# A change to a kernel

A Trainium2 kernel in raw Bass. Each change is traced through the code before it is run; then its result is given, and at the end why.

## The inputs

From the reference program:

~~~python
kernel_name = 'mk_gnn_preln_d2_gnn_r8_5fbe4b'
~~~

The reference program's inputs, by name, type and shape:

~~~text
x: float32 [1250, 512]
src: int32 [40000]
dst: int32 [40000]
edge_attr_512: float32 [40000, 512]
L0_gnn_Wm: float32 [512, 512]
L0_gnn_bm: float32 [512]
L0_gnn_Wu: float32 [512, 1024]
L0_gnn_bu: float32 [512]
L0_gnn_gamma: float32 [512]
L0_gnn_beta: float32 [512]
L1_gnn_W1: float32 [512, 1024]
L1_gnn_b1: float32 [1024]
L1_gnn_W2: float32 [1024, 512]
L1_gnn_b2: float32 [512]
L1_gnn_eps: float32 [1]
~~~

## The kernel

This version passes the check below. Parts that the changes do not touch are left out, as marked.

~~~python
from contextlib import ExitStack
import concourse.bass as bass
from concourse import mybir
F32 = mybir.dt.float32
F32R = mybir.dt.float32r
BF16 = mybir.dt.bfloat16
I32 = mybir.dt.int32
U16 = mybir.dt.uint16
ALU = mybir.AluOpType
ACT = mybir.ActivationFunctionType
AX = mybir.AxisListType
P = 128
SUB = 4
SLOTS = 4
HOTS = 2
W = 12
WS = 24
QUAD = 32
EPS = 1e-5
COUNT_MAX = 4096
PREP_OFFS = 12
PREP_KEYS = 19
PREP_ALL = 21
def gnn_kernel(nc, x, src, dst, edge, Wm, bm, Wu, bu, gamma, beta, W1, b1, W2, b2, eps, out):
    N, D = x.shape
    E = edge.shape[0]
    HID = W1.shape[1]
    NT = -(-N // P)
    NP = NT * P
    TAIL = N - (NT - 1) * P
    FC = D // P
    KC = HID // P
    GE = SUB * P
    NG = -(-E // GE)
    ETAIL = E - (NG - 1) * GE
    GP = NG + 1
    HB = NT
    KW = HB * W
    AW = NP + W
    SWD = NP + QUAD
    QS = [(0, 512), (512, 512), (1024, 256)]
    NQ = len(QS)
    ORDER = list(range(4)) + list(range(8, NT)) + list(range(4, 8))
    EARLY = len(ORDER) - 4
    PAUSE = 2
    SLOT = [b if b < EARLY else b + PAUSE for b in range(NT)]
    H1_AT = [4, 5, 7, 9]
    WU_ORDER = list(range(FC, 2 * FC)) + list(range(FC))
    assert ETAIL % 2 == 0 and ETAIL <= GE // 2 and D == GE and FC == 4 and sum(n for _, n in QS) == NP
    assert len(QS) == 3 and QS[2][1] * 2 == 512
    at = [-(-nc.sbuf_base // 64) * 64]
    def place(name, shape, dt, offset=None):
        size = mybir.dt.size(dt)
        for n in shape[1:]:
            size *= n
        if offset is None:
            offset = at[0]
            at[0] += -(-size // 32) * 32
        return nc.alloc_sbuf_tensor_at(name, shape, dt, offset=offset), offset
    X, x_at = place("X", [P, NT, D], F32)
    Hl, _ = place("Hl", [P, NT, D], F32R, x_at)
    Hh, hh_at = place("Hh", [P, NT, D], F32R)
    NW1 = NT - FC
    Wu1T, _ = place("Wu1T", [P, FC, D], F32, hh_at + NW1 * D * 4)
    U, u_at = place("U", [P, NT, D], F32)
    A16, a16_at = place("A16", [P, HB, AW], U16)
    aggT, agg_at = place("aggT", [P, FC, SWD], F32)
    CT, _ = place("CT", [P, FC, D], F32)
    W1s, _ = place("W1s", [P, FC, HID], F32)
# ... lines 70 to 76 left out
    late_temps_at = at[0]
    assert late_temps_at + 7 * GE * 4 <= stream_at + NT * NP * 4 + 3 * D * 4
    at[0] = max(at[0], stream_at + NT * NP * 4 + 3 * D * 4)
    genD, _ = place("genD", [P, SUB, P], F32, stream_at + SUB * D * 4)
    WuN, _ = place("WuN", [P, FC, 2 * D], F32, agg_at)
    Wu2T, _ = place("Wu2T", [P, FC, D], F32, hh_at)
    WmN, _ = place("WmN", [P, FC, D], F32, u_at)
    bmB, _ = place("bmB", [P, FC, P], F32, u_at + 8192)
    AR, _ = place("AR", [P, NT, NP], F32R, stream_at)
    AF, _ = place("AF", [P, NT, NP], F32, stream_at)
    hid, _ = place("hid", [P, KC, NP], F32, stream_at)
    fold, _ = place("fold", [P, HB // 2, NP], U16, stream_at + 7 * NP * 4)
    spare = stream_at + NT * NP * 4
    gammaB, _ = place("gammaB", [P, D], F32, spare)
    betaB, _ = place("betaB", [P, D], F32, spare + 2048)
    b2B, _ = place("b2B", [P, D], F32, spare + 4096)
    W2s, _ = place("W2s", [P, KC, D], F32, a16_at)
    g_tmp = {}
    g_names = ["dst_f", "bigE", "bigA", "valid", "srel", "wrel", "dE", "dA", "hi_f", "lo_f", "key", "tmp"]
    g_places = [u_at + 10240 + n * GE * 4 for n in range(5)] + [hh_at + 8192 + n * GE * 4 for n in range(2)]
    g_places += [late_temps_at + n * GE * 4 for n in range(5)]
    assert len(g_places) == len(g_names) and u_at + 10240 + 5 * GE * 4 <= u_at + NT * D * 4
    for name, where in zip(g_names, g_places):
        g_tmp[name], _ = place("g_" + name, [P, GE], F32, where)
    dst_f, bigE, bigA, valid, srel, wrel, dE, dA, hi_f, lo_f, key, tmpf = g_tmp.values()
    dst_i, _ = place("dst_i", [P, GE], I32, late_temps_at + 5 * GE * 4)
    src_i, _ = place("src_i", [P, GE], I32, late_temps_at + 6 * GE * 4)
    hi_i, _ = place("hi_i", [P, GE], I32, a16_at)
    lo_i, _ = place("lo_i", [P, GE], I32, a16_at + GE * 4)
    ZL = -(-2 * GE * 4 // (AW * 2))
    idx_at = -(-at[0] // 32) * 32
    idxT = {n: place("T_" + n, [P, SUB, GP], F32)[0] for n in ("srel", "key", "lo", "dE", "dA", "hi")}
    iotaF, _ = place("iotaF", [P, P], F32)
    iotaB, _ = place("iotaB", [P, P], BF16)
    ident, _ = place("ident", [P, P], F32)
    pid, _ = place("pid", [P, 1], F32)
    onesF, _ = place("onesF", [P, 1], F32)
    mhalf, _ = place("mhalf", [P, NT], F32)
    buB, buB_at = place("buB", [P, D], F32)
    cbB, _ = place("cbB", [P, D], F32)
    bmC, _ = place("bmC", [P, FC], F32)
    b1C, _ = place("b1C", [P, KC], F32)
    epsC, _ = place("epsC", [P, 1], F32)
    eps1, _ = place("eps1", [P, 1], F32)
    m4, _ = place("m4", [P, 8], F32)
    offs, _ = place("offs", [P, 8], U16)
    offrow, _ = place("offrow", [1, (NG + 1) * 8], U16)
    most, _ = place("most", [P, 1], F32)
    most1_f, _ = place("most1_f", [1, 1], F32)
    most1, _ = place("most1", [1, 1], I32)
    nunc_f, _ = place("nunc_f", [1, 2], F32)
    nunc, _ = place("nunc", [1, 2], I32)
    stats, _ = place("stats", [P, NT, 6], F32)
    mv, _ = place("mv", [P, NT, 2], F32)
    stats2, _ = place("stats2", [P, NT, 6], F32, buB_at)
    mv2, _ = place("mv2", [P, NT, 2], F32)
    ve, _ = place("ve", [P, NT], F32)
    ve2, _ = place("ve2", [P, NT], F32)
    rs, _ = place("rs", [P, NT], F32)
    rs2, _ = place("rs2", [P, NT], F32)
    nb, _ = place("nb", [P, NT], F32)
    degs, _ = place("degs", [P, NT], F32)
    rdeg, _ = place("rdeg", [P, NT], F32)
    has, _ = place("has", [P, NT], F32)
    TB = 3
    Dsum, _ = place("Dsum", [P, NP], F32, idx_at)
    tt = [place(f"tt{i}", [P, D], F32, idx_at + i * 2048)[0] for i in range(TB)]
    h0t = [place(f"h0t{i}", [P, D], F32, a16_at + 20480 + i * 2048)[0] for i in range(2)] + [place("h0t2", [P, D], F32)[0]]
    xt = [place(f"xt{i}", [P, D], F32, a16_at + 16384 + i * 2048)[0] for i in range(2)] + [place("xt2", [P, D], F32)[0]]
    assert a16_at + 20480 + 4096 <= a16_at + HB * AW * 2
    assert at[0] <= nc.sbuf_usable_end, at[0] - nc.sbuf_usable_end
    ctx = ExitStack()
    with ctx:
        ps = ctx.enter_context(nc.psum_tensor("ps", [P, 8, 512], F32))
        def sem(name):
            return ctx.enter_context(nc.semaphore(name))
# ... lines 153 to 161 left out
        ident_ready = sem("ident_ready")
        offs_in = sem("offs_in")
        a_zero = sem("a_zero")
        idxT_mm = sem("idxT_mm")
# ... lines 166 to 250 left out
        block = ctx.enter_context(nc.Block())
        edge_g = edge[0:(NG - 1) * GE, :].rearrange("(g h p j) d -> g p h j d", h=2, p=P, j=2)
        edge_tail = edge[(NG - 1) * GE:E, :].rearrange("(p j) d -> p j d", j=2)
        TP = ETAIL // 2
        VE_AT = NT + 1
        NB_AT = VE_AT + 2
        H0_AT = [15, 15, 16, 17, 18, 19, 20, 21, 22, 23]
        T_AT = [17, 18] + [5 * b + 12 for b in range(2, NT)]
        U_AT = [5 * b + 21 for b in range(NT)]
        HH_AT = [T_AT[b] + 2 for b in range(NW1)] + [U_AT[NT - 1] + 2 + b for b in range(FC)]
        ASIDE = [("product", k) for k in range(FC + 1)] + [("indices", q) for q in range(3, 6)]
        ASIDE = dict(enumerate(ASIDE)) | {T_AT[b]: ("transpose", b) for b in range(NT)} | {U_AT[b]: ("u1", b) for b in range(NT)}
        ASIDE_ORDER = [ASIDE[n] for n in sorted(ASIDE)]
        ASIDE_BANK = {what: 6 + n % 2 for n, what in enumerate(ASIDE_ORDER)}
        assert len(ASIDE) == FC + 4 + 2 * NT and HH_AT[-1] < NG and U_AT[-1] + 1 < NG
        @block.sync
        def _(sp):
            sp.wait_ge(pads_set, 2)
            for t, a in ((dst_i, dst), (src_i, src)):
                sp.dma_start(t[0:NG - 1, :], a[0:(NG - 1) * GE].rearrange("(g e) -> g e", e=GE)).then_inc(idx_in, 16)
                sp.dma_start(t[NG - 1:NG, 0:ETAIL], a[(NG - 1) * GE:E].rearrange("(g e) -> g e", g=1)).then_inc(idx_in, 16)
            sp.dma_start(WuN[:, :, 0:D], Wu[:, 0:D].rearrange("(o p) i -> p o i", p=P)).then_inc(wu1_in, 16)
            sp.dma_start(WmN[:], Wm.rearrange("(m p) i -> p m i", p=P)).then_inc(wm_in, 16)
            sp.wait_ge(pads_set, 3)
            sp.dma_start(X[:, 0:NT - 1, :], x[0:(NT - 1) * P, :].rearrange("(b p) d -> p b d", p=P)).then_inc(x_in, 16)
            sp.dma_start(X[0:TAIL, NT - 1, :], x[(NT - 1) * P:N, :]).then_inc(x_in, 16)
            sp.dma_start(buB[:], bu.rearrange("(a d) -> a d", a=1).broadcast_to([P, D])).then_inc(small_in, 16)
            sp.dma_start(bmC[:], bm.rearrange("(m p) -> p m", p=P), allow_slow_non_contiguous=True).then_inc(small_in, 16)
            sp.dma_start(b1C[:], b1.rearrange("(k p) -> p k", p=P), allow_slow_non_contiguous=True).then_inc(small_in, 16)
            sp.dma_start(epsC[:], eps.rearrange("(a d) -> a d", a=1).broadcast_to([P, 1])).then_inc(small_in, 16)
            for n in range(NG):
                if n >= SLOTS:
                    sp.wait_ge(sums_done, n - SLOTS + 1)
                if n < NG - 1:
                    sp.dma_start(ea[n % SLOTS][:].rearrange("p (h j) d -> p h j d", h=2), edge_g[n]).then_inc(ea_in[n % SLOTS], 16)
                else:
                    sp.dma_start(ea[n % SLOTS][0:TP, 0:2, :], edge_tail).then_inc(ea_in[n % SLOTS], 16)
            sp.dma_start(W1s[:], W1.rearrange("(f p) h -> p f h", p=P)).then_inc(w1_in, 16)
            sp.wait_ge(add_step, NG * SUB)
            sp.wait_ge(sum_step, NG * 2)
            sp.wait_ge(prep, PREP_ALL)
            uncovered = sp.value_load(nunc[0:1, 0:1], min_val=0, max_val=2 * E)
            with sp.If(uncovered > 0):
                with sp.Fori(0, NT) as b:
# ... lines 295 to 302 left out
            for t, a in ((gammaB, gamma), (betaB, beta), (b2B, b2)):
                sp.dma_start(t[:], a.rearrange("(a d) -> a d", a=1).broadcast_to([P, D])).then_inc(late_in, 16)
            def load_x(b):
                if b >= TB:
                    sp.wait_ge(x1_ready, b - TB + 1)
                elif b == 0:
                    sp.wait_ge(conv, NT)
                    sp.wait_ge(fold_step, 1)
                    sp.wait_ge(conv_exact, 1)
                t = ORDER[b]
                rows = P if t < NT - 1 else TAIL
                sp.dma_start(xt[b % TB][0:rows, :], x[t * P:t * P + rows, :]).then_inc(xt_in[b % TB], 16)
            for b in range(TB):
# ... lines 316 to 319 left out
            for b in range(NT):
                rows = P if b < NT - 1 else TAIL
                sp.wait_ge(y_done, b + 1)
                sp.dma_start(out[b * P:b * P + rows, :], U[0:rows, b, :]).then_inc(stored, 16)
            sp.wait_ge(stored, 16 * NT)
        @block.gpsimd
        def _(pool):
            nc.gpsimd.memset(dst_i[:], NP - 1).then_inc(pads_set, 1)
            nc.gpsimd.memset(src_i[:], 0).then_inc(pads_set, 1)
            nc.gpsimd.memset(X[:, NT - 1, :], 0.0).then_inc(pads_set, 1)
# ... lines 330 to 333 left out
            nc.gpsimd.memset(onesF[:], 1.0).then_inc(consts, 1)
            nc.gpsimd.memset(offs[:], 0).then_inc(consts, 1)
            pool.wait_ge(small_in, 64)
            nc.gpsimd.tensor_copy(bmB[:], bmC[:].rearrange("p (m a) -> p m a", a=1).broadcast_to([P, FC, P])).then_inc(bmB_done, 1)
            G = slice(0, NG)
            pool.wait_ge(prep, PREP_KEYS)
            nc.gpsimd.tensor_scalar(valid[G, :], dst_f[G, :], 1.0, None, ALU.add).then_inc(outside_ready, 1)
            pool.wait_ge(outside_ready, 1)
            nc.gpsimd.tensor_tensor(bigE[G, :], valid[G, :], bigE[G, :], ALU.mult).then_inc(outside_ready, 1)
            nc.gpsimd.tensor_tensor(bigA[G, :], valid[G, :], bigA[G, :], ALU.mult).then_inc(outside_ready, 1)
            pool.wait_ge(outside_ready, 3)
            nc.gpsimd.tensor_scalar(dE[G, :], bigE[G, :], 1.0, None, ALU.subtract).then_inc(outside_ready, 1)
            nc.gpsimd.tensor_scalar(dA[G, :], bigA[G, :], 1.0, None, ALU.subtract).then_inc(outside_ready, 1)
            pool.wait_ge(consts, 4)
            pool.wait_ge(ve_ready, 1)
            nc.gpsimd.tensor_tensor(rs[:], ve[:], mhalf[:], ALU.pow).then_inc(rs_ready, 1)
            with pool.Fori(0, NT) as b:
                pool.wait_ge(hi0_ready, b + 1)
                pool.wait_ge(hT_mm, b + 1)
                nc.gpsimd.tensor_tensor(Hl[:, bass.ds(b, 1), :], X[:, bass.ds(b, 1), :], Hh[:, bass.ds(b, 1), :].bitcast(F32),
                                        ALU.subtract).then_inc(low0_ready, 1)
            pool.wait_ge(low0_ready, NT)
            def ahead(b):
                pool.wait_ge(xt_in[b % TB], 16 * (b // TB + 1))
                nc.gpsimd.tensor_tensor(xt[b % TB][:], xt[b % TB][:], betaB[:], ALU.add).then_inc(xb_ready, 1)
                nc.gpsimd.tensor_tensor(h0t[b % TB][:], Hh[:, ORDER[b], :].bitcast(F32), Hl[:, ORDER[b], :].bitcast(F32), ALU.add).then_inc(h0t_ready, 1)
# ... lines 360 to 373 left out
            pool.wait_ge(h1_ready, NT)
            pool.wait_ge(split1, NT)
            with pool.Fori(0, NT) as b:
                t = U[:, bass.ds(b, 1), :]
                nc.gpsimd.tensor_tensor(t, t, b2B[:].rearrange("p (a d) -> p a d", a=1), ALU.add).then_inc(res_step, 1)
                pool.wait_ge(res_step, b * 3 + 1)
                nc.gpsimd.tensor_tensor(t, t, Hh[:, bass.ds(b, 1), :].bitcast(F32), ALU.add).then_inc(res_step, 1)
                pool.wait_ge(res_step, b * 3 + 2)
                nc.gpsimd.tensor_tensor(t, t, Hl[:, bass.ds(b, 1), :].bitcast(F32), ALU.add).then_inc(res_step, 1)
        @block.scalar
        def _(act):
            act.dma_start(WuN[:, :, D:], Wu[:, D:].rearrange("(o p) i -> p o i", p=P)).then_inc(wu2_in, 16)
            def wuT(n):
                k = WU_ORDER[n]
                act.wait_ge(wuT_mm, n + 1)
                nc.scalar.copy(Wu1T[:, k, :] if k < FC else Wu2T[:, k - FC, :], ps[:, 6 + n % 2, :]).then_inc(wuT_done, 1)
            def zero(t, shape, ready):
                nc.scalar.activation(t, iotaF[:, 0:1].rearrange("p (a b) -> p a b", a=1).broadcast_to(shape), ACT.Copy, scale=0.0).then_inc(ready, 1)
            act.wait_ge(consts, 1)
            zero(A16[:, ZL:, :].bitcast(F32), [P, HB - ZL, AW // 2], a_zero)
            for n in range(2 * FC):
                wuT(n)
            zero(aggT[:], [P, FC, SWD], a_zero)
            act.wait_ge(prep, PREP_OFFS)
            act.dma_start(offrow[0:1, 0:NG * 8].rearrange("a (g k) -> a g k", k=8)[:, :, 0:SUB], offs[0:NG, 0:SUB]).then_inc(offs_in, 16)
            act.dma_start(offrow[0:1, 8:].rearrange("a (g k) -> a g k", k=8)[:, :, SUB:], offs[0:NG, SUB:8]).then_inc(offs_in, 16)
            act.wait_ge(prep, PREP_KEYS)
            zero(A16[:, 0:ZL, :].bitcast(F32), [P, ZL, AW // 2], a_zero)
            def source_hots(n):
                h = n % HOTS
                if n >= HOTS:
                    act.wait_ge(counts_done, n - HOTS + 1)
                for j in range(SUB):
                    ins = nc.scalar.activation(square[h][:, j, :], iotaF[:], ACT.Square, bias=idxT["lo"][:, j, n:n + 1], scale=-1.0)
                ins.then_inc(square_ready, 1)
                act.wait_ge(square_ready, n + 1)
                nc.scalar.activation(oneS[h][:], square[h][:], ACT.Relu, bias=onesF[:, 0:1], scale=-1.0).then_inc(hotA_ready, 1)
            def packed_copy(n):
                act.wait_ge(sums_done, n + 1)
                if n >= HOTS:
                    act.wait_ge(turned, n - HOTS + 1)
                nc.scalar.copy(packed_sums[n % HOTS][:], ps[:, n % 2, 0:D // 2]).then_inc(packed_out, 1)
            def h0(b):
                nc.scalar.activation(X[:, b, :], X[:, b, :], ACT.Relu, bias=nb[:, b:b + 1], scale=rs[:, b:b + 1]).then_inc(h0_ready, 1)
            def transposed_h0(b):
                act.wait_ge(hT_mm, b + 1)
                nc.scalar.copy(U[:, b, :], ps[:, ASIDE_BANK["transpose", b], :]).then_inc(hT_done, 1)
            def high_h0(b):
                act.wait_ge(h0_ready, b + 1)
                if b >= NW1:
                    act.wait_ge(u1_mm, NT)
                nc.scalar.copy(Hh[:, b, :], X[:, b, :]).then_inc(hi0_ready, 1)
            def product_out(k):
                act.wait_ge(ct_mm, k + 1)
                nc.scalar.copy(CT[:, k, :], ps[:, ASIDE_BANK["product", k], :]).then_inc(ct_done, 1)
            def indices_out(q, name):
                act.wait_ge(idxT_mm, q + 1)
                nc.scalar.copy(idxT[name][:, :, 0:NG], ps[:, ASIDE_BANK["indices", q], 0:SUB * GP].rearrange("p (j g) -> p j g", j=SUB)[:, :, 0:NG]).then_inc(idxT_out, 1)
            act.wait_ge(consts, 5)
            act.wait_ge(idxT_done, 3)
            for n in range(HOTS):
                source_hots(n)
            for n in range(NG):
# ... lines 437 to 439 left out
                if n - 1 in ASIDE:
                    kind, k = ASIDE[n - 1]
                    if kind == "product" and k < FC:
                        product_out(k)
                    elif kind == "indices":
                        indices_out(k, ("hi", "dE", "dA")[k - 3])
                    elif kind == "transpose":
# ... lines 447 to 457 left out
            for b in range(NT):
                if b == 7:
                    act.wait_ge(dsum_ready, 1)
                nc.scalar.copy(AR[:, b, :], A16[:, b, 0:NP]).then_inc(conv, 1)
            act.wait_ge(most_ready, 2)
            large = act.value_load(most1[0:1, 0:1], min_val=0, max_val=E + P)
            act.wait_ge(conv, NT)
            with act.If(large > COUNT_MAX):
                act.wait_ge(spec_mm, 1)
                for c in range(NT):
                    ins = nc.scalar.copy(AF[:, c, :], A16[:, c, 0:NP])
                ins.then_inc(conv_exact, 1)
            with act.Else():
                nc.scalar.sem_inc(conv_exact, 1)
            def gelu(b):
                act.wait_ge(t_ready, b + 1)
                nc.scalar.activation(tt[b % TB][:], tt[b % TB][:], ACT.Gelu).then_inc(g_ready, 1)
            def h1(b):
                t = ORDER[b]
                act.wait_ge(nb2_ready, b + 1)
                act.wait_ge(h0t_ready, b + 1)
                act.wait_ge(ab_mm, b + 1)
                nc.scalar.activation(X[:, t, :], U[:, t, :], ACT.Relu, bias=nb[:, b:b + 1], scale=rs2[:, b:b + 1]).then_inc(h1_ready, 1)
            def h1_high(b):
                act.wait_ge(h1_ready, b + 1)
                nc.scalar.copy(Hh[:, ORDER[b], :], X[:, ORDER[b], :]).then_inc(hi1_ready, 1)
            def h1T(b):
                t = ORDER[b]
                act.wait_ge(h1T_mm, b + 1)
                act.wait_ge(c_mm, b + 1)
                nc.scalar.activation(aggT[:, :, t * P:(t + 1) * P], ps[:, 6 + b % 2, :].rearrange("p (f n) -> p f n", f=FC),
                                     ACT.Copy, scale=eps1[:, 0:1]).then_inc(h1T_done, 1)
# ... lines 490 to 494 left out
            act.wait_ge(rst_mm, 4)
            def hidden(start, cols, n):
                for k in range(KC):
                    act.wait_ge(hid_mm, n * KC + k + 1)
                    nc.scalar.activation(hid[:, k, bass.ds(start, cols)], ps[:, k % 4, 0:cols], ACT.Relu,
                                         bias=b1C[:, k:k + 1]).then_inc(hid_done, 1)
            with act.Fori(0, NQ - 1) as q:
                hidden(q * 512, 512, q)
            hidden(QS[-1][0], N - QS[-1][0], NQ - 1)
        @block.vector
        def _(dve):
            V = nc.vector
            count = [0]
            def step(ins):
                count[0] += 1
                ins.then_inc(prep, 1)
                dve.wait_ge(prep, count[0])
            V.memset(ps[:, 0:2, 0:D // 2], 0.0).then_inc(banks_zero, 1)
            dve.wait_ge(consts, 2)
            V.tensor_scalar(ident[:], iotaF[:], pid[:, 0:1], None, ALU.is_equal).then_inc(ident_ready, 1)
            dve.wait_ge(idx_in, 64)
            G = slice(0, NG)
            def tiles(t, n=SUB):
                return t[G, :].rearrange("g (j p) -> g j p", j=n)
            def least(first, n):
                return m4[G, first:first + n].rearrange("g (j a) -> g j a", a=1).broadcast_to([NG, n, GE // n])
            step(V.tensor_copy(dst_f[G, :], dst_i[G, :]))
            step(V.tensor_reduce(m4[G, 0:SUB], tiles(dst_f), AX.X, ALU.min))
            step(V.tensor_reduce(m4[G, SUB:SUB + 2], m4[G, 0:SUB].rearrange("g (h j) -> g h j", h=2), AX.X, ALU.min))
            dve.wait_ge(consts, 6)
            step(V.tensor_copy(offs[G, 0:SUB + 2], m4[G, 0:SUB + 2]))
            step(V.tensor_tensor(tiles(wrel), tiles(dst_f), least(0, SUB), ALU.subtract))
            step(V.tensor_tensor(tiles(srel, 2), tiles(dst_f, 2), least(SUB, 2), ALU.subtract))
            step(V.tensor_scalar(valid[G, :], dst_f[G, :], float(N), None, ALU.is_lt))
            step(V.scalar_tensor_tensor(bigE[G, :], srel[G, :], float(WS), valid[G, :], ALU.is_ge, ALU.mult))
            step(V.scalar_tensor_tensor(bigA[G, :], wrel[G, :], float(W), valid[G, :], ALU.is_ge, ALU.mult))
            step(V.scalar_tensor_tensor(tmpf[G, :], bigE[G, :], 1.0, bigA[G, :], ALU.mult, ALU.add))
            step(V.tensor_reduce(m4[G, 6:7], tmpf[G, :], AX.X, ALU.add))
            step(V.tensor_copy(offs[G, 6:7], m4[G, 6:7]))
            assert count[0] == PREP_OFFS
            step(V.tensor_scalar(hi_i[G, :], src_i[G, :], 7, None, ALU.logical_shift_right))
            step(V.tensor_scalar(lo_i[G, :], src_i[G, :], P - 1, None, ALU.bitwise_and))
            step(V.tensor_copy(hi_f[G, :], hi_i[G, :]))
            step(V.tensor_copy(lo_f[G, :], lo_i[G, :]))
            step(V.scalar_tensor_tensor(key[G, :], hi_f[G, :], float(W), wrel[G, :], ALU.mult, ALU.add))
            step(V.tensor_scalar(tmpf[G, :], wrel[G, :], float(W), 4096.0, ALU.is_ge, ALU.mult))
            step(V.tensor_tensor(key[G, :], key[G, :], tmpf[G, :], ALU.add))
            assert count[0] == PREP_KEYS
            for q, name in enumerate(("srel", "key", "lo")):
                dve.wait_ge(idxT_mm, q + 1)
                V.tensor_copy(idxT[name][:, :, 0:NG], ps[:, q, 0:SUB * GP].rearrange("p (j g) -> p j g", j=SUB)[:, :, 0:NG]).then_inc(idxT_done, 1)
            def sums_hots(n):
                if n >= HOTS:
                    dve.wait_ge(sums_done, n - HOTS + 1)
                n1 = idxT["srel"][:, :, n:n + 1].broadcast_to([P, SUB, WS])
                V.tensor_tensor(oneD[n % HOTS][:], iotaF[:, 0:WS].rearrange("p (a n) -> p a n", a=1).broadcast_to([P, SUB, WS]), n1,
                                ALU.is_equal).then_inc(hotD_ready, 1)
            def counts_hots(n):
                if n >= HOTS:
                    dve.wait_ge(counts_done, n - HOTS + 1)
                n1 = idxT["key"][:, :, n:n + 1].broadcast_to([P, SUB, KW])
                V.tensor_tensor(oneK[n % HOTS][:], iotaF[:, 0:KW].rearrange("p (a n) -> p a n", a=1).broadcast_to([P, SUB, KW]), n1,
                                ALU.is_equal).then_inc(hotK_ready, 1)
            def offsets(n, first, end):
                _, loaded = nc.values_load_multi_w_load_instructions(
                    offrow[0:1, n * 8 + first:n * 8 + end], engines=(mybir.EngineType.DVE,), min_val=0, max_val=NP - 1,
                    skip_runtime_bounds_check_because="each is the least of indices of nodes")
                return loaded
            def add_counts(n, j, first):
                cols = A16[:, :, bass.ds(first, W)]
                if j == 0:
                    dve.wait_ge(counts_done, n + 1)
                if n > 0 or j > 0:
                    dve.wait_ge(add_step, n * SUB + j)
                V.tensor_tensor(cols, ps[:, 4 + n % 2, j * KW:(j + 1) * KW].rearrange("p (h w) -> p h w", w=W), cols, ALU.add).then_inc(add_step, 1)
            def add_sums_of(n, half, first):
                cols = aggT[:, :, bass.ds(first, WS)]
                if half == 0:
                    dve.wait_ge(turned, n + 1)
                if n > 0 or half > 0:
                    dve.wait_ge(sum_step, n * 2 + half)
                sums = ps[:, 2 + n % 2, 0:D // 2].rearrange("p (f q) -> p f q", f=FC)[:, :, half * QUAD:half * QUAD + WS]
                V.tensor_tensor(cols, sums, cols, ALU.add).then_inc(sum_step, 1)
            def bias_out():
                dve.wait_ge(ct_mm, FC + 1)
                V.tensor_copy(cbB[:], ps[:, ASIDE_BANK["product", FC], :]).then_inc(cb_done, 1)
            def u1(b):
                dve.wait_ge(u1_mm, b + 1)
                V.tensor_tensor(U[:, b, :], ps[:, ASIDE_BANK["u1", b], :], buB[:], ALU.add).then_inc(u1_done, 1)
            dve.wait_ge(idxT_done, 3)
            for n in range(HOTS):
                sums_hots(n)
                counts_hots(n)
            dve.wait_ge(offs_in, 32)
            step(V.tensor_reduce(nunc_f[0:1, 0:1], offrow[0:1, 8:].rearrange("a (g k) -> a k g", k=8)[:, 6, :], AX.X, ALU.add))
            step(V.tensor_copy(nunc[0:1, 0:1], nunc_f[0:1, 0:1]))
            assert count[0] == PREP_ALL
            dve.wait_ge(a_zero, 3)
            dve.wait_ge(x_in, 32)
            dve.wait_ge(small_in, 64)
            for n in range(NG):
                first = offsets(n, 0, SUB + 2 if n > 0 else SUB)
                add_counts(n, 0, first[0])
                if n + HOTS < NG:
                    sums_hots(n + HOTS)
                add_counts(n, 1, first[1])
                if n + HOTS < NG:
                    counts_hots(n + HOTS)
                add_counts(n, 2, first[2])
                if n > 0:
                    add_sums_of(n - 1, 0, first[SUB])
                add_counts(n, 3, first[3])
                if n > 0:
                    add_sums_of(n - 1, 1, first[SUB + 1])
                if n < NT:
                    V.bn_stats(stats[:, n, :], X[:, n, :]).then_inc(ln0, 1)
                elif n == NT:
                    dve.wait_ge(ln0, NT)
                    for b in range(NT):
                        V.bn_aggr(mv[:, b, :], stats[:, b, :]).then_inc(ln0, 1)
                elif n == VE_AT:
                    dve.wait_ge(ln0, 2 * NT)
                    V.tensor_scalar(ve[:], mv[:, :, 1], EPS, None, ALU.add).then_inc(ve_ready, 1)
                elif n == NB_AT:
                    dve.wait_ge(rs_ready, 1)
                    V.scalar_tensor_tensor(nb[:], mv[:, :, 0], -1.0, rs[:], ALU.mult, ALU.mult).then_inc(nb_ready, 1)
                if n - 1 in ASIDE:
                    kind, k = ASIDE[n - 1]
                    if kind == "product" and k == FC:
                        bias_out()
                    elif kind == "u1":
                        u1(k)
            first = offsets(NG, SUB, SUB + 2)
            for half in range(2):
                add_sums_of(NG - 1, half, first[half])
            dve.wait_ge(add_step, NG * SUB)
            dve.wait_ge(sum_step, NG * 2)
            uncovered = dve.value_load(nunc[0:1, 0:1], min_val=0, max_val=2 * E)
            with dve.If(uncovered > 0):
                with dve.Fori(0, NT) as b:
                    with dve.Fori(0, NG) as g:
                        dve.wait_ge(gen_mm, b * NG + g + 1)
                        for j in range(SUB):
                            last = V.tensor_scalar(genD[:, j, :], iotaF[:], idxT["dE"][:, j, bass.ds(g, 1)], None, ALU.is_equal)
                        last.then_inc(gen_hot, 1)
                        dve.wait_ge(gen_mm, b * NG + g + 2)
                        V.tensor_tensor(aggT[:, :, bass.ds(b * P, P)], ps[:, 0, :].rearrange("p (f n) -> p f n", f=FC),
                                        aggT[:, :, bass.ds(b * P, P)], ALU.add).then_inc(gen_add, 1)
                        dve.wait_ge(gen_add, b * NG + g + 1)
                    V.tensor_scalar(idxT["dE"][:, :, 0:NG], idxT["dE"][:, :, 0:NG], float(-P), None, ALU.add).then_inc(gen_step, 1)
                    dve.wait_ge(gen_step, b + 1)
                with dve.Fori(0, NT) as b:
                    with dve.Fori(0, HB) as h:
                        V.tensor_scalar(idxT["key"][:, :, 0:NG], idxT["hi"][:, :, 0:NG], 0.0, None, ALU.is_equal).then_inc(gen_step, 1)
                        with dve.Fori(0, NG) as g:
                            dve.wait_ge(gen_step, b * (2 * HB + 2) + h * 2 + NT + 1)
                            dve.wait_ge(gen_mm, NT * NG + (b * HB + h) * NG + g + 1)
                            for j in range(SUB):
                                V.tensor_scalar(oneS[0][:, j, :], iotaB[:], idxT["lo"][:, j, bass.ds(g, 1)], None, ALU.is_equal)
                                last = V.tensor_scalar(oneS[1][:, j, :], iotaB[:], idxT["dA"][:, j, bass.ds(g, 1)],
                                                       idxT["key"][:, j, bass.ds(g, 1)], ALU.is_equal, ALU.mult)
# ... lines 656 to 659 left out
                            dve.wait_ge(gen_add, NT * NG + (b * HB + h) * NG + g + 1)
                        V.tensor_scalar(idxT["hi"][:, :, 0:NG], idxT["hi"][:, :, 0:NG], -1.0, None, ALU.add).then_inc(gen_step, 1)
                        dve.wait_ge(gen_step, b * (2 * HB + 2) + h * 2 + NT + 2)
                    V.tensor_scalar(idxT["hi"][:, :, 0:NG], idxT["hi"][:, :, 0:NG], float(HB), None, ALU.add).then_inc(gen_step, 1)
                    V.tensor_scalar(idxT["dA"][:, :, 0:NG], idxT["dA"][:, :, 0:NG], float(-P), None, ALU.add).then_inc(gen_step, 1)
                    dve.wait_ge(gen_step, (b + 1) * (2 * HB + 2) + NT)
                V.nop()
            V.nop().then_inc(summed, 1)
            dve.wait_ge(summed, 1)
            f = fold
            V.tensor_tensor(f[:], A16[:, 0:5, 0:NP], A16[:, 5:10, 0:NP], ALU.add).then_inc(fold_step, 1)
            dve.wait_ge(fold_step, 1)
            V.tensor_tensor(f[:, 0:2, :], f[:, 0:2, :], f[:, 2:4, :], ALU.add).then_inc(fold_step, 1)
# ... lines 673 to 676 left out
            dve.wait_ge(dsum_ready, 1)
            V.tensor_reduce(most[:], Dsum[:], AX.X, ALU.max).then_inc(fold_step, 1)
            dve.wait_ge(most_mm, 1)
            V.tensor_reduce(most1_f[0:1, 0:1], ps[0:1, 4, 0:P], AX.X, ALU.max).then_inc(most_ready, 1)
            dve.wait_ge(most_ready, 1)
            V.tensor_copy(most1[0:1, 0:1], most1_f[0:1, 0:1]).then_inc(most_ready, 1)
            dve.wait_ge(deg_mm, 1)
            V.tensor_scalar(degs[:], ps[:, 5, 0:NT], 1.0, None, ALU.max).then_inc(deg_step, 1)
            V.tensor_scalar(has[:], ps[:, 5, 0:NT], 1.0, None, ALU.min).then_inc(deg_step, 1)
            dve.wait_ge(deg_step, 2)
            V.reciprocal(rdeg[:], degs[:]).then_inc(deg_step, 1)
# ... lines 688 to 691 left out
            dve.wait_ge(deg_step, 3 + NT)
            def packed(first):
                return ps[:, first:first + 2, :].rearrange("p k (g n) -> p (k g) n", g=2)
            def add_sums(products, start):
                part = aggT[:, :, start:start + products.shape[-1]]
                return V.tensor_tensor(part, products, part, ALU.add)
            dve.wait_ge(agg_mm, 1)
            add_sums(ps[:, 0:FC, :], 0).then_inc(agg_done, 1)
            dve.wait_ge(agg_mm, 2)
            add_sums(packed(6), QS[2][0]).then_inc(agg_done, 1)
            def update(b):
                dve.wait_ge(c_mm, b + 1)
                V.scalar_tensor_tensor(tt[b % TB][:], ps[:, 4 + b % 2, :], rdeg[:, ORDER[b]:ORDER[b] + 1], U[:, ORDER[b], :], ALU.mult, ALU.add).then_inc(t_ready, 1)
            def add_h0(b):
                dve.wait_ge(g_ready, b + 1)
                dve.wait_ge(h0t_ready, b + 1)
                V.tensor_tensor(tt[b % TB][:], tt[b % TB][:], h0t[b % TB][:], ALU.add).then_inc(o_sum, 1)
            def o_moments(b):
                dve.wait_ge(o_sum, b + 1)
                V.bn_stats(stats[:, b, :], tt[b % TB][:]).then_inc(o_stats, 1)
            def o_moments2(b):
                dve.wait_ge(o_stats, b + 1)
                V.bn_aggr(mv[:, b, :], stats[:, b, :]).then_inc(o_aggr, 1)
            def o_variance(b):
                dve.wait_ge(o_aggr, b + 1)
                V.tensor_scalar(ve[:, b:b + 1], mv[:, b, 1:2], EPS, None, ALU.add).then_inc(ve1_ready, 1)
            def center(b):
                dve.wait_ge(o_aggr, b + 1)
                V.scalar_tensor_tensor(tt[b % TB][:], tt[b % TB][:], mv[:, b, 0:1], gammaB[:], ALU.subtract, ALU.mult).then_inc(centered, 1)
            def add_x(b):
                dve.wait_ge(centered, b + 1)
                dve.wait_ge(rs1_ready, b + 1)
                dve.wait_ge(xb_ready, b + 1)
                V.scalar_tensor_tensor(U[:, ORDER[b], :], tt[b % TB][:], rs[:, b:b + 1], xt[b % TB][:], ALU.mult, ALU.add).then_inc(x1_ready, 1)
            def x1_moments(b):
                dve.wait_ge(x1_ready, b + 1)
                V.bn_stats(stats2[:, b, :], U[:, ORDER[b], :]).then_inc(x1_stats, 1)
            def x1_moments2(b):
                dve.wait_ge(x1_stats, b + 1)
                V.bn_aggr(mv2[:, b, :], stats2[:, b, :]).then_inc(x1_aggr, 1)
            def x1_variance(b):
                dve.wait_ge(x1_aggr, b + 1)
                V.tensor_scalar(ve2[:, b:b + 1], mv2[:, b, 1:2], EPS, None, ALU.add).then_inc(ve2_ready, 1)
            def shift(b):
                dve.wait_ge(rs2_ready, b + 1)
                V.scalar_tensor_tensor(nb[:, b:b + 1], mv2[:, b, 0:1], -1.0, rs2[:, b:b + 1], ALU.mult, ALU.mult).then_inc(nb2_ready, 1)
            def low_h1(b):
                dve.wait_ge(hi1_ready, b + 1)
                dve.wait_ge(h1T_mm, b + 1)
                V.tensor_tensor(Hl[:, ORDER[b], :], X[:, ORDER[b], :], Hh[:, ORDER[b], :].bitcast(F32), ALU.subtract).then_inc(split1, 1)
            dve.wait_ge(late_in, 48)
            STEPS = [(update, 0), (center, 2), (add_h0, 1), (add_x, 2), (o_moments, 1), (shift, 3), (x1_moments, 2), (o_moments2, 1),
                     (x1_moments2, 2), (o_variance, 1), (x1_variance, 2), (low_h1, 4)]
            for k in range(SLOT[-1] + 5):
                if k == SLOT[EARLY] - 1:
                    dve.wait_ge(ab_mm, NT)
                    for first, end in ((0, P), (P, 512)):
                        add_sums(ps[:, 0:FC, first:end], QS[1][0] + first).then_inc(agg_done, 1)
                for work, lag in STEPS:
                    if k - lag in SLOT:
# ... lines 752 to 756 left out
            for b in range(NT):
                dve.wait_ge(y_mm, b + 1)
                dve.wait_ge(res_step, 3 * b + 3)
                rows = P if b < NT - 1 else TAIL
                V.tensor_tensor(U[0:rows, b, :], ps[0:rows, 4 + b % 2, :], U[0:rows, b, :], ALU.add).then_inc(y_done, 1)
        @block.tensor
        def _(pe):
            T = nc.tensor
            pe.wait_ge(ident_ready, 1)
            pe.wait_ge(wu2_in, 16)
            def transpose_wu(n):
                k = WU_ORDER[n]
                for o in range(FC):
                    last = T.transpose(ps[:, 6 + n % 2, o * P:(o + 1) * P], WuN[:, o, k * P:(k + 1) * P], ident[:])
                last.then_inc(wuT_mm, 1)
# ... lines 772 to 778 left out
            def product(k, to):
                if k == FC:
                    pe.wait_ge(bmB_done, 1)
                for m in range(FC):
                    last = T.matmul(ps[:, to, :], WmN[:, m, k * P:(k + 1) * P] if k < FC else bmB[:, m, :], Wu2T[:, m, :],
                                    start=m == 0, stop=m == FC - 1)
                last.then_inc(ct_mm, 1)
            def transpose_indices(q, name, mine, to):
                for j in range(SUB):
                    cols = slice((j // 2) * (GE // 2) + j % 2, (j // 2 + 1) * (GE // 2), 2) if name in ("srel", "dE") else slice(j * P, (j + 1) * P)
                    last = T.transpose(ps[:, to, j * GP:j * GP + NG], mine[0:NG, cols], ident[0:NG, 0:NG])
                last.then_inc(idxT_mm, 1)
            pe.wait_ge(banks_zero, 1)
            pe.wait_ge(prep, PREP_KEYS)
            for q, (name, mine) in enumerate((("srel", srel), ("key", key), ("lo", lo_f))):
                transpose_indices(q, name, mine, q)
            pe.wait_ge(idxT_done, 3)
# ... lines 796 to 809 left out
            def counts(n):
                h = n % HOTS
                pe.wait_ge(hotK_ready, n + 1)
                pe.wait_ge(hotA_ready, n + 1)
                if n >= 2:
                    pe.wait_ge(add_step, (n - 1) * SUB)
                for j in range(SUB):
                    last = T.matmul(ps[:, 4 + n % 2, j * KW:(j + 1) * KW], oneS[h][:, j, :], oneK[h][:, j, :], start=True, stop=True)
                last.then_inc(counts_done, 1)
            def turn(n):
                pe.wait_ge(packed_out, n + 1)
                if n >= 2:
                    pe.wait_ge(sum_step, (n - 1) * 2)
                for c in range(2):
                    last = T.transpose(ps[:, 2 + n % 2, c * P:(c + 1) * P], packed_sums[n % HOTS][:, c * P:(c + 1) * P], ident[:])
                last.then_inc(turned, 1)
            def transpose_h0(b, to):
                pe.wait_ge(h0_ready, b + 1)
                for f in range(FC):
                    last = T.transpose(ps[:, to, f * P:(f + 1) * P], X[:, b, f * P:(f + 1) * P], ident[:])
                last.then_inc(hT_mm, 1)
            def u1(b, to):
                pe.wait_ge(hT_done, b + 1)
                for f in range(FC):
                    last = T.matmul(ps[:, to, :], U[:, b, f * P:(f + 1) * P], Wu1T[:, f, :], start=f == 0, stop=f == FC - 1)
                last.then_inc(u1_mm, 1)
            def bank_free(what):
                kind, k = what
                if kind == "product" and k < FC:
                    pe.wait_ge(ct_done, k + 1)
                elif kind == "product":
                    pe.wait_ge(cb_done, 1)
                elif kind == "indices":
                    pe.wait_ge(idxT_out, k - 2)
                elif kind == "transpose":
                    pe.wait_ge(hT_done, k + 1)
                else:
                    pe.wait_ge(u1_done, k + 1)
            pe.wait_ge(wm_in, 16)
            for n in range(NG):
# ... lines 850 to 853 left out
                if n in ASIDE:
# ... lines 855 to 859 left out
                    if kind == "product":
                        product(k, to)
                    elif kind == "indices":
                        name, mine = (("hi", hi_f), ("dE", dE), ("dA", dA))[k - 3]
                        if name == "dE":
                            pe.wait_ge(outside_ready, 5)
                        transpose_indices(k, name, mine, to)
                    elif kind == "transpose":
                        transpose_h0(k, to)
                    else:
                        u1(k, to)
            turn(NG - 1)
            pe.wait_ge(prep, PREP_ALL)
            uncovered = pe.value_load(nunc[0:1, 0:1], min_val=0, max_val=2 * E)
            with pe.If(uncovered > 0):
                pe.wait_ge(add_step, NG * SUB)
# ... lines 876 to 891 left out
            def bank(chunk, f, lo, hi):
                if chunk in ("A", "AB"):
                    return ps[:, f, lo:hi]
                first = 4 if chunk in ("B", "E") else 6
                return ps[:, first + f // 2, (f % 2) * 256 + lo:(f % 2) * 256 + hi]
            NODES = {"A": QS[0], "AB": QS[1], "D": QS[2], "E": QS[2], "B": (QS[1][0], 256), "C": (QS[1][0] + 256, 256)}
            def times_A(exact, c, chunk, first_c, last_c):
                start, cols = NODES[chunk]
                for f in range(FC):
# ... lines 901 to 903 left out
                    if exact:
                        T.matmul(to, Hh[:, c, rows].bitcast(F32), AF[:, c, start:start + cols], start=start_bank, stop=False)
                        last = T.matmul(to, Hl[:, c, rows].bitcast(F32), AF[:, c, start:start + cols], start=False, stop=stop_bank)
                    else:
                        T.matmul(to, Hh[:, c, rows], AR[:, c, start:start + cols], start=start_bank, stop=False)
                        last = T.matmul(to, Hl[:, c, rows], AR[:, c, start:start + cols], start=False, stop=stop_bank)
                return last
            def transpose_h1(b):
                t = ORDER[b]
                pe.wait_ge(h1_ready, b + 1)
                if b >= 2:
                    pe.wait_ge(h1T_done, b - 1)
                for f in range(FC):
                    last = T.transpose(ps[:, 6 + b % 2, f * P:(f + 1) * P], X[:, t, f * P:(f + 1) * P], ident[:])
                last.then_inc(h1T_mm, 1)
            def map_agg(b):
                if b >= 2:
                    pe.wait_ge(t_ready, b - 1)
                for f in range(FC):
                    last = T.matmul(ps[:, 4 + b % 2, :], aggT[:, f, ORDER[b] * P:(ORDER[b] + 1) * P], CT[:, f, :], start=f == 0, stop=f == FC - 1)
                last.then_inc(c_mm, 1)
            def layers(exact):
                if exact:
# ... lines 927 to 929 left out
                    last.then_inc(agg_mm, 1)
                else:
                    pe.wait_ge(spec_mm, 1)
                    T.sem_inc(agg_mm, 1)
# ... lines 934 to 937 left out
                def enter(b, chunks):
                    pe.wait_ge(split1, b + 1)
                    for chunk in chunks:
                        last = times_A(exact, ORDER[b], chunk, b == 0, b == NT - 1)
                    return last
                pe.wait_ge(agg_done, 1)
                for c in range(NT):
# ... lines 945 to 1001 left out
            def hidden(start, cols, n):
                for k in range(KC):
                    pe.wait_ge(hid_done, n * KC + k + 1)
                    for f in range(FC):
                        last = T.matmul(ps[:, k % 4, 0:cols], W1s[:, f, k * P:(k + 1) * P], aggT[:, f, bass.ds(start, cols)],
                                        start=f == 0, stop=f == FC - 1)
                    last.then_inc(hid_mm, 1)
# ... lines 1009 to 1021 left out
_INS = ['x', 'src', 'dst', 'edge_attr_512', 'L0_gnn_Wm', 'L0_gnn_bm', 'L0_gnn_Wu', 'L0_gnn_bu', 'L0_gnn_gamma',
        'L0_gnn_beta', 'L1_gnn_W1', 'L1_gnn_b1', 'L1_gnn_W2', 'L1_gnn_b2', 'L1_gnn_eps']
_OUTS = [((1250, 512), 'float32')]
def kernel(**inputs):
# ... lines 1026 to 1031 left out
    for name in _INS:
        a = _np.ascontiguousarray(inputs[name])
        arrays[f"in_{name}_dram"] = a
        args.append(nc.dram_tensor(f"in_{name}_dram", a.shape, _mybir.dt.from_np(a.dtype), kind="ExternalInput").ap())
    for i, (shape, dtype) in enumerate(_OUTS):
        dt = _mybir.dt.from_np(_np.dtype(dtype))
        args.append(nc.dram_tensor(f"out_{i}_dram", shape, dt, kind="ExternalOutput").ap())
# ... lines 1039 to 1042 left out
~~~

## The check

Each version is built for the chip and then run in the instruction-level simulator with its race detector on. The run must end, and the outputs must be finite and agree with the reference within bounds. A version can fail by a data race, a semaphore race, a deadlock, NaN or inf, wrong values, a read of memory that it has not written, or a refusal by the build. The simulator fills memory that was never written with NaN and refuses most reads of bytes that still belong to an earlier tile.

## Change 1, to the kernel above

~~~diff
--- before.py
+++ after.py
@@ -120,7 +120,8 @@
     eps1, _ = place("eps1", [P, 1], F32)
     m4, _ = place("m4", [P, 8], F32)
     offs, _ = place("offs", [P, 8], U16)
-    offrow, _ = place("offrow", [1, (NG + 1) * 8], U16)
+    offrow, offrow_at = place("offrow", [1, NG * 8], U16)
+    offpair, _ = place("offpair", [1, NG * 4], I32, offrow_at)
     most, _ = place("most", [P, 1], F32)
     most1_f, _ = place("most1_f", [1, 1], F32)
     most1, _ = place("most1", [1, 1], I32)
@@ -395,8 +396,7 @@
                 wuT(n)
             zero(aggT[:], [P, FC, SWD], a_zero)
             act.wait_ge(prep, PREP_OFFS)
-            act.dma_start(offrow[0:1, 0:NG * 8].rearrange("a (g k) -> a g k", k=8)[:, :, 0:SUB], offs[0:NG, 0:SUB]).then_inc(offs_in, 16)
-            act.dma_start(offrow[0:1, 8:].rearrange("a (g k) -> a g k", k=8)[:, :, SUB:], offs[0:NG, SUB:8]).then_inc(offs_in, 16)
+            act.dma_start(offrow[:].rearrange("a (g k) -> a g k", k=8), offs[0:NG, :]).then_inc(offs_in, 16)
             act.wait_ge(prep, PREP_KEYS)
             zero(A16[:, 0:ZL, :].bitcast(F32), [P, ZL, AW // 2], a_zero)
             def source_hots(n):
@@ -516,21 +516,22 @@
             G = slice(0, NG)
             def tiles(t, n=SUB):
                 return t[G, :].rearrange("g (j p) -> g j p", j=n)
-            def least(first, n):
-                return m4[G, first:first + n].rearrange("g (j a) -> g j a", a=1).broadcast_to([NG, n, GE // n])
+            firsts = m4[G, 0:SUB].rearrange("g (h j) -> g h j", h=2)
+            def least(t):
+                return t.broadcast_to([NG, t.shape[1], GE // t.shape[1]])
             step(V.tensor_copy(dst_f[G, :], dst_i[G, :]))
             step(V.tensor_reduce(m4[G, 0:SUB], tiles(dst_f), AX.X, ALU.min))
-            step(V.tensor_reduce(m4[G, SUB:SUB + 2], m4[G, 0:SUB].rearrange("g (h j) -> g h j", h=2), AX.X, ALU.min))
+            step(V.tensor_tensor(firsts[:, :, 0], firsts[:, :, 0], firsts[:, :, 1], ALU.min))
             dve.wait_ge(consts, 6)
-            step(V.tensor_copy(offs[G, 0:SUB + 2], m4[G, 0:SUB + 2]))
-            step(V.tensor_tensor(tiles(wrel), tiles(dst_f), least(0, SUB), ALU.subtract))
-            step(V.tensor_tensor(tiles(srel, 2), tiles(dst_f, 2), least(SUB, 2), ALU.subtract))
+            step(V.tensor_copy(offs[G, 0:SUB], m4[G, 0:SUB]))
+            step(V.tensor_tensor(tiles(wrel), tiles(dst_f), least(m4[G, 0:SUB].rearrange("g (j a) -> g j a", a=1)), ALU.subtract))
+            step(V.tensor_tensor(tiles(srel, 2), tiles(dst_f, 2), least(firsts[:, :, 0:1]), ALU.subtract))
             step(V.tensor_scalar(valid[G, :], dst_f[G, :], float(N), None, ALU.is_lt))
             step(V.scalar_tensor_tensor(bigE[G, :], srel[G, :], float(WS), valid[G, :], ALU.is_ge, ALU.mult))
             step(V.scalar_tensor_tensor(bigA[G, :], wrel[G, :], float(W), valid[G, :], ALU.is_ge, ALU.mult))
             step(V.scalar_tensor_tensor(tmpf[G, :], bigE[G, :], 1.0, bigA[G, :], ALU.mult, ALU.add))
-            step(V.tensor_reduce(m4[G, 6:7], tmpf[G, :], AX.X, ALU.add))
-            step(V.tensor_copy(offs[G, 6:7], m4[G, 6:7]))
+            step(V.tensor_reduce(m4[G, SUB:SUB + 1], tmpf[G, :], AX.X, ALU.add))
+            step(V.tensor_copy(offs[G, SUB:SUB + 1], m4[G, SUB:SUB + 1]))
             assert count[0] == PREP_OFFS
             step(V.tensor_scalar(hi_i[G, :], src_i[G, :], 7, None, ALU.logical_shift_right))
             step(V.tensor_scalar(lo_i[G, :], src_i[G, :], P - 1, None, ALU.bitwise_and))
@@ -555,11 +556,15 @@
                 n1 = idxT["key"][:, :, n:n + 1].broadcast_to([P, SUB, KW])
                 V.tensor_tensor(oneK[n % HOTS][:], iotaF[:, 0:KW].rearrange("p (a n) -> p a n", a=1).broadcast_to([P, SUB, KW]), n1,
                                 ALU.is_equal).then_inc(hotK_ready, 1)
-            def offsets(n, first, end):
+            def offsets(n):
                 _, loaded = nc.values_load_multi_w_load_instructions(
-                    offrow[0:1, n * 8 + first:n * 8 + end], engines=(mybir.EngineType.DVE,), min_val=0, max_val=NP - 1,
-                    skip_runtime_bounds_check_because="each is the least of indices of nodes")
-                return loaded
+                    offpair[0:1, n * 4:n * 4 + SUB // 2], engines=(mybir.EngineType.DVE,), min_val=0, max_val=(NP << 16) - 1,
+                    skip_runtime_bounds_check_because="each is a pair of least indices of nodes")
+                firsts = []
+                for pair in loaded:
+                    firsts += [pair & 0xFFFF, pair >> 16]
+                return [nc.s_assert_within(first, 0, NP - 1, skip_runtime_bounds_check_because="each is the least of indices of nodes")
+                        for first in firsts]
             def add_counts(n, j, first):
                 cols = A16[:, :, bass.ds(first, W)]
                 if j == 0:
@@ -585,27 +590,29 @@
             for n in range(HOTS):
                 sums_hots(n)
                 counts_hots(n)
-            dve.wait_ge(offs_in, 32)
-            step(V.tensor_reduce(nunc_f[0:1, 0:1], offrow[0:1, 8:].rearrange("a (g k) -> a k g", k=8)[:, 6, :], AX.X, ALU.add))
+            dve.wait_ge(offs_in, 16)
+            step(V.tensor_reduce(nunc_f[0:1, 0:1], offrow[:].rearrange("a (g k) -> a k g", k=8)[:, SUB, :], AX.X, ALU.add))
             step(V.tensor_copy(nunc[0:1, 0:1], nunc_f[0:1, 0:1]))
             assert count[0] == PREP_ALL
             dve.wait_ge(a_zero, 3)
             dve.wait_ge(x_in, 32)
             dve.wait_ge(small_in, 64)
+            before, first = None, offsets(0)
             for n in range(NG):
-                first = offsets(n, 0, SUB + 2 if n > 0 else SUB)
                 add_counts(n, 0, first[0])
                 if n + HOTS < NG:
                     sums_hots(n + HOTS)
                 add_counts(n, 1, first[1])
                 if n + HOTS < NG:
                     counts_hots(n + HOTS)
+                following = offsets(n + 1) if n + 1 < NG else None
                 add_counts(n, 2, first[2])
                 if n > 0:
-                    add_sums_of(n - 1, 0, first[SUB])
+                    add_sums_of(n - 1, 0, before[0])
                 add_counts(n, 3, first[3])
                 if n > 0:
-                    add_sums_of(n - 1, 1, first[SUB + 1])
+                    add_sums_of(n - 1, 1, before[2])
+                before, first = first, following
                 if n < NT:
                     V.bn_stats(stats[:, n, :], X[:, n, :]).then_inc(ln0, 1)
                 elif n == NT:
@@ -624,9 +631,8 @@
                         bias_out()
                     elif kind == "u1":
                         u1(k)
-            first = offsets(NG, SUB, SUB + 2)
             for half in range(2):
-                add_sums_of(NG - 1, half, first[half])
+                add_sums_of(NG - 1, half, before[2 * half])
             dve.wait_ge(add_step, NG * SUB)
             dve.wait_ge(sum_step, NG * 2)
             uncovered = dve.value_load(nunc[0:1, 0:1], min_val=0, max_val=2 * E)
~~~

### Trace

1. The hunks in order.
 - Placement: `offrow` goes from (NG+1)*8 to NG*8 U16. `offpair` is a new I32 view at `offrow_at` with NG*4 elements.
 - ACT: two DMAs from `offs` become one, and `offs_in` rises 16 rather than 32.
 - DVE prep: the half minima are now computed in place in m4 columns 0 and 2. `least` takes an AP, and the uncovered count moves from column 6 to column 4 (SUB).
 - `offsets(n)`: loads two I32 words and splits each one.
 - Main loop: the wait becomes `offs_in` 16, the count is summed from column SUB, and offsets are carried as `before`, `first`, `following`.
 - Epilogue: uses `before[2 * half]`.

2. Placement. The new size is NG*16 bytes for `offrow` and NG*4*4 = NG*16 bytes for `offpair`, so they cover the same bytes. The offset is explicit, so `at[0]` does not move for the alias. The growth is zero or negative. If `place` starts on a 32-byte boundary, a 4-byte access is aligned. `at[0]` starts at a multiple of 64 and grows by multiples of 32 in the printed lines, which agrees with the Trainium skill's SBUF page on operand start alignment (a multiple of the element size).

3. DMA. The destination is `offrow[:]` viewed as [1, NG, 8], and the source is `offs[0:NG, :]`, [NG, 8]. Both have NG*8 U16 elements, in runs of 16 bytes. The old pair had the same rank difference ([1, NG, 4] against [NG, 4]).
 Are all source bytes written? Columns 0..3 come from the `tensor_copy` of step 4 and column 4 from step 12. Columns 5..7 come from the GpSimd `memset(offs[:], 0)`, the last printed increment of `consts`. DVE waits `consts` 6 before writing `offs`, and ACT waits `prep` 12 after that, so the memset is ordered before the DMA through DVE. The destination is now wholly written, including columns 5..7.

4. `offs_in`. One DMA gives 16, and DVE waits 16. The Trainium skill's DMA page says that only the full 16 means all data landed, and here 16 is the full count of the only increment. No partial sum of two DMAs can satisfy the wait. No other printed line waits on `offs_in`.

5. Prep count. The steps are: copy dst_f, reduce, min, copy offs, wrel, srel, valid, bigE, bigA, tmpf, reduce, copy. That is 12, equal to `PREP_OFFS`. Seven more give 19, and two later give 21. All thresholds still match.

6. In-place min. `firsts[:, :, 0]` picks m4 columns 0 and 2, and `firsts[:, :, 1]` picks 1 and 3. Output and in0 are the same elements at the same step, so there is no shifted overlap. All operands are fp32 SBUF starting at partition 0, so there is no quadrant difference. `step` waits on completion before and after, which covers the same-engine read-after-write that the Trainium skill's VectorE page warns of.

7. Is window 0 still right when its base is min(tile 0, tile 1)? Take minima 40, 44, 47, 52. m4 becomes 40, 44, 47, 52 and nothing changes. Take 44, 40, 52, 47: m4 becomes 40, 40, 47, 47. wrel of tile 0 is dst-40, which is never negative. Where wrel >= 12, the key gets 4096 added and so matches no iota value, and bigA marks the edge for the general path. The window is added at 40, read from the same `offs` value. So the bases used for the key and for the address agree in either case.

8. srel. `least(firsts[:, :, 0:1])` has shape [NG, 2, 1] and is broadcast to [NG, 2, 256]. `tiles(srel, 2)` is [NG, 2, 256]. For wrel, [NG, 4, 1] becomes [NG, 4, 128]. The half bases sit in columns 0 and 2, the same minimum as the old columns 4 and 5.

9. Count column. `m4[G, 4:5]` is written after its last other use, and `offs[G, 4:5]` follows it. The most per group is 2*512 = 1024, which fits U16. The reduce over `[:, SUB, :]` reads element g*8+4 for g = 0..NG-1. The old layout held group g in row g+1 and began at 8; the new one is unshifted on both write and read.

10. Splitting. Group n starts at U16 n*8, byte 16n, I32 index n*4. `n*4:n*4+2` covers U16 0..3. The low half of word 0 is tile 0 and the high half is tile 1; word 1 gives tiles 2 and 3. This rests on little-endian storage. NP is 1280 from `QS`, so the largest word is 1279*65536+1279, below the bound 1280*65536-1 = 83,886,079 and below 2^31. The sign bit is clear, so `>> 16` gives 0..1279 with either kind of shift.

11. Can the build take `pair & 0xFFFF`, `pair >> 16` and `nc.s_assert_within`? Scalar expressions are lowered to register operations, and the assert gives the range 0..1279 to each slice. The A16 slice ends at 1279+12 = 1291, inside AW = 1292. The aggT slice ends at 1279+24 = 1303, inside SWD = 1312. Whether these two operators and that call are accepted is builder behaviour the printed lines do not show, and the Trainium skill does not say. Nothing printed speaks against them.

12. Rotation. n = 0: `first` is group 0, `following` is group 1, no sums. n = 1: `before` is group 0, and `add_sums_of(0, 0, before[0])` and `add_sums_of(0, 1, before[2])` use its half bases. n = 40: counts use group 40, sums of 39 use group 39. n = NG-1: `following` is None; after rotation `before` is group NG-1 and `first` is None. The epilogue uses before[0] and before[2], never None.

13. Do held values go stale? Each call returns new values, and at most three groups are alive, two loaded words each, or four derived values each if these are materialised: up to about 12. The old loop created up to six per trip over all unrolled groups (HH_AT forces NG above 71), so registers were already being released after use. Nothing printed rewrites `offrow` after the DMA, so even late evaluation gives the same numbers.

14. Neighbours. `offsets(n + 1)` sits between `counts_hots` and `add_counts(n, 2)`. It adds no wait or increment. `add_step` and `sum_step` sequences are unchanged: add_step reaches 4 per group, sum_step 2 per group. PE's waits `(n - 1) * SUB` and `(n - 1) * 2` are met in the same order, so no new cycle arises.

15. Weighing. No data race, count mismatch or unwritten read was found. The riskiest new access is the dynamic slice addressed by half of a packed word; it closes by `offpair[0:1, n * 4:n * 4 + SUB // 2]` matching the eight-U16 rows, with each half asserted to 0..NP-1. What remains is acceptance of the scalar expressions by the build and register pressure. The forecast is a pass.

Verdict before the run: it passes the check (chance of passing: 84 in 100).

### Result

The version read memory that it had not written, or went out of bounds.

~~~text
RuntimeError: Attempt to read data for sbuf tensor offpair_122 (id: 79) accessed memory that's potentially conflicting with
  - offrow_121 (line 59, 
~~~

## Trying a fix

The message says that a read through `offpair_122` (id 79) met bytes potentially conflicting with `offrow_121`; it is cut after "(line 59, ". The change gives both tensors the offset `offrow_at` and NG*16 bytes. ACT's DMA writes them through `offrow[:]`, DVE waits `offs_in` 16 and sums the count through `offrow`, then `offsets(0)` loads `offpair[0:1, 0:2]`, a tensor that nothing writes. The added `offpair` placement sets this off: ordering is complete, but the bytes belong to the other tensor. A repair has to write and read the row through one tensor. Keeping `offpair` alone leaves the packed loads untouched: the DMA source is bitcast to I32, and each group's count is word `SUB // 2`, whose high half is column 5, zero from the `offs` memset.

~~~diff
--- before.py
+++ after.py
@@ -121,6 +121,5 @@
     m4, _ = place("m4", [P, 8], F32)
     offs, _ = place("offs", [P, 8], U16)
-    offrow, offrow_at = place("offrow", [1, NG * 8], U16)
-    offpair, _ = place("offpair", [1, NG * 4], I32, offrow_at)
+    offpair, _ = place("offpair", [1, NG * 4], I32)
     most, _ = place("most", [P, 1], F32)
     most1_f, _ = place("most1_f", [1, 1], F32)
@@ -397,5 +396,5 @@
             zero(aggT[:], [P, FC, SWD], a_zero)
             act.wait_ge(prep, PREP_OFFS)
-            act.dma_start(offrow[:].rearrange("a (g k) -> a g k", k=8), offs[0:NG, :]).then_inc(offs_in, 16)
+            act.dma_start(offpair[:].rearrange("a (g k) -> a g k", k=4), offs[0:NG, :].bitcast(I32)).then_inc(offs_in, 16)
             act.wait_ge(prep, PREP_KEYS)
             zero(A16[:, 0:ZL, :].bitcast(F32), [P, ZL, AW // 2], a_zero)
@@ -592,5 +591,5 @@
                 counts_hots(n)
             dve.wait_ge(offs_in, 16)
-            step(V.tensor_reduce(nunc_f[0:1, 0:1], offrow[:].rearrange("a (g k) -> a k g", k=8)[:, SUB, :], AX.X, ALU.add))
+            step(V.tensor_reduce(nunc_f[0:1, 0:1], offpair[:].rearrange("a (g k) -> a k g", k=4)[:, SUB // 2, :], AX.X, ALU.add))
             step(V.tensor_copy(nunc[0:1, 0:1], nunc_f[0:1, 0:1]))
             assert count[0] == PREP_ALL
~~~

The DMA, the count and the loads now name one tensor, so no read crosses to another owner. Its size stays NG*16 bytes, and `offs_in` still rises by 16. Each count is at most 1024 with a zero high half, hence exact in fp32. The new risk is the bitcast of `offs`; the printed `A16` zeroing already widens U16 in this way. Splitting the packed words in registers could still hide a fault, though the build evidently accepted it. Chance of passing: 85 in 100.

The patched version passed the check.

The run confirms that the row, written and read as `offpair`, is accepted, and that the bitcast of `offs` and the packed loads work in the simulator; it was not run on a chip. The patch quiets the ownership check: the same bytes move under the same waits, and nothing is given up. The count's move to I32 words was not tested alone.

## Why change 1 failed

The deciding rule is the stated check, which refuses a read of bytes still belonging to another tile. Equal offsets and sizes do not hand the bytes from one tensor to the other.

Before the change the DMAs wrote `offrow`, and the offsets and the count were read from `offrow` itself.

On a chip the failing version would read the same address after `dve.wait_ge(offs_in, 16)`, the full count at which the Trainium skill's DMA page says all data has landed. By the code only the checker objects; not run on a chip.

The trace in hindsight. Step 2 is true in what it states, "so they cover the same bytes" included, but it stops too early. It checked size, offset and alignment of the alias, and not whether a read under the second name is legal. It never asked who writes `offpair` under that name. Step 3 then traced the writer of every column of `offs` that the DMA copies into `offrow`, and step 15 concluded "No data race, count mismatch or unwritten read was found", although the only printed access to `offpair` is a read. Step 15 is the false step: what remained was not only the scalar expressions and register pressure, and its forecast of a pass was wrong.

The check itself names bytes "that still belong to an earlier tile". The kernel also prints the accepted form of a changed dtype, `A16[...].bitcast(F32)`, on the same tensor.

Step 15 placed the remaining risk in scalar expressions and registers; the patched version keeps both and passes. The arithmetic in steps 5, 7, 9, 10 and 12 holds on recount, as do the slice ends in step 11.

To carry over. When a change places a second tensor over an existing one to reinterpret its dtype, look for a write under the new name before the first read; under this check, write and read the bytes through one tensor, and change the dtype with a view such as `.bitcast`.
